# A change to a kernel

A Trainium2 kernel in raw Bass. Each change is traced through the code before it is run; then its result is given, and at the end why.

## The inputs

From the reference program:

~~~python
kernel_name = 'mk_vit_tower_postln_d1_tok_img256_r4_409163'
~~~

The reference program's inputs, by name, type and shape:

~~~text
x: float32 [8, 64, 128, 64]
L0_tok_W: float32 [64, 1152]
L0_ffn_router_w: float32 [8, 64]
L0_ffn_w1: float32 [8, 64, 64]
L0_ffn_b1: float32 [8, 64]
L0_ffn_w2: float32 [8, 64, 64]
L0_ffn_b2: float32 [8, 64]
~~~

## The kernel

This version passes the check below. Parts that the changes do not touch are left out, as marked.

~~~python
import math
from contextlib import ExitStack
import numpy as np
import concourse.bass as bass
from concourse import mybir
F32 = mybir.dt.float32
F16 = mybir.dt.float16
BF16 = mybir.dt.bfloat16
ALU = mybir.AluOpType
ACT = mybir.ActivationFunctionType
AX = mybir.AxisListType
B, C, T, V = 8, 64, 128, 64
PATCH, STRIDE = 16, 8
NP = (T + STRIDE - PATCH) // STRIDE + 1
NM = T // STRIDE
NF = 2 * (PATCH // 2 + 1)
FH = NF // 2
D = 64
E = 8
HALF = STRIDE // 2
BP = B // 2
NT = BP * NP
NTOK = 128 * NT
QC = 1024
NQ = NTOK // QC
PAIRS = NT // 2
BATCHES = ((0, 1), (1, 3), (3, 5), (5, 8))
BATCH_AT = (3, 12, 21)
EARLY = 2
BUSY_AHEAD, BUSY_BEHIND = 14, (4, 6)
LATE_SQUARES = {10: 6, 16: 7}
LATE_HIGHS = {12: 5, 22: 6, 30: 7}
LATE_NORMS = {12: 6, 18: 7}
NS = NQ * NT
NC = NQ * PAIRS
SLOT_BANK = (0, 2)
def slot_of(s):
    return s % 2
def sums_bank(q):
    return 4 + 2 * ((q + 1) % 2)
def sums_part_at(q):
    return 17 if q < NQ - 1 else 3
def batch_of(g):
    return [n for n, (a, b) in enumerate(BATCHES) if a <= g < b][0]
(SUM_HH, LEAST, INV_H, MINUS_MEAN, MEAN8, VAR_H, VAR_S, COV, SUM8, OF_H, OF_S, VAR_OUT, INV_OUT, KAPPA, SHARE, DEN,
 SUM_SS, SUM_HS, NORM, INV, ALPHA, ONE, TWO, VAR) = range(24)
ROWS = 24
NPAIR = E // 2
G = 8
NG = NT // G
TP = G // 2
HID = NPAIR * 128
BLK = TP * 128
PARTS = 3
STEPS = 12
PIECES = [(z, 0, TP) for z in range(NG - 1)] + [(NG - 1, 0, TP // 2), (NG - 1, TP // 2, TP)]
MASKS = 2 * PARTS
XR = 3
XLEN = NM * HALF * V
CONSTS = 128 + HALF * NF + E + D + 1 + G
LATE_CONSTS = MASKS + 128
# ... lines 62 to 91 left out
def tower(nc, x, W, router_w, w1, b1, w2, b2, consts, out):
    ctx = ExitStack()
    with ctx:
        def sb(name, shape, dt):
            return ctx.enter_context(nc.sbuf_tensor(name, shape, dt))
        def sem(name):
            return ctx.enter_context(nc.semaphore(name))
        cst = sb("cst", [128, CONSTS], F32)
        ident = cst[:, 0:128]
        dft = cst[:, 128:128 + HALF * NF].rearrange("p (s g) -> p s g", s=HALF)
        at = 128 + HALF * NF
# ... lines 103 to 105 left out
        minus_half = cst[:, at + D + 1:at + D + 1 + G]
        ident16 = sb("ident16", [128, 128], F16)
        sel = sb("sel", [128, HID], F16)
        cst2 = sb("cst2", [128, LATE_CONSTS], F32)
        part_mask, to_rows = cst2[:, 0:MASKS], cst2[0:E, MASKS:]
# ... lines 111 to 114 left out
        probs = ring[:, 0:8 * QC].rearrange("p (i q) -> p i q", i=8)
        probs_lo = ring[:, 8 * QC:12 * QC].bitcast(F16).rearrange("p (i q) -> p i q", i=8)
        sums = sb("sums", [128, B * (NM + 1) * V], F32)
        prod = sums[:, :].rearrange("p (b m c v) -> p b m c v", b=BP, m=NM + 1, c=2)
        outT = sums[:, 0:NTOK]
        big = sb("big", [128, NTOK], F32)
        hilo, lohi = (big[:, i * NTOK // 2:(i + 1) * NTOK // 2].bitcast(F16) for i in range(2))
        h = sb("h", [128, NT, D], F32)
        f = sb("f", [128, NT, D], F32)
        wraw = f[0:D, 0:NF, :]
        wdft = [h[:, NF * i:NF * i + NF, :].rearrange("p (r f) o -> p r f o", r=2) for i in range(2)]
        wsum = [h[:, 2 * NF + 14 * i:2 * NF + 14 * i + 14, :] for i in range(2)]
        fs = sb("fs", [128, NT, 2 * D], F16)
        sel_f = fs[:, 0:2 * HID // (2 * D), :].rearrange("p j o -> p (j o)").bitcast(F32)
        squares = sb("squares", [128, 2, G, D], F32)
# ... lines 130 to 135 left out
        w1s = sb("w1s", [128, HID], F32)
        routers = sb("routers", [128, 2 * E], F32)
        b2raw = sb("b2raw", [E, D], F32)
        b2f = sb("b2f", [128, 4, D], F32)
# ... lines 140 to 142 left out
        b1s = sb("b1s", [128, NPAIR], F32)
        hT = big[:, 0:NTOK // 2]
        comb = sb("comb", [128, 2, TP, 128], F16)
        combT = sb("combT", [128, 2, BLK], F16)
        late = ring[:, 0:15 * 512].rearrange("p (i t) -> p i t", t=512)
        hid, hidc, yT = late[:, 0:4], late[:, 4:8], late[:, 8:10]
        sq_o = late[:, 13, :].rearrange("p (j o) -> p j o", o=D)
        sq_s, by_s = squares[:, 0], squares[:, 1]
        sq_h = rtmp[:, 0:G, :].rearrange("p (j o) k -> p j (o k)", o=1)
        combine = comb.rearrange("p i j (n k) -> p i (j n) k", n=2)
        ps = ctx.enter_context(nc.psum_tensor("ps", [128, 4096], F32))
        def bank(i, n=1):
            return ps[:, 512 * i:512 * (i + n)]
        def pieces_of(z):
            return [w for w, piece in enumerate(PIECES) if piece[0] == z]
        def result_bank(w):
            return bank(7) if w == NG else bank(5)
        def part_bank(x, b):
            return bank(sums_bank(x) + b) if x < NQ - 1 else bank(5 + b)
        b2_rows = bank(6)[:, 256:256 + D]
        s_cst, s_self, s_wg, s_xe, s_w, s_w1r = (sem(n) for n in ("s_cst", "s_self", "s_wg", "s_xe", "s_w", "s_w1r"))
        s_xb = [sem(f"s_x{i}") for i in range(XR)]
# ... lines 165 to 172 left out
        (s_mean, s_hc, s_hcsq, s_vh, s_at, s_spc, s_spq, s_cr, s_vs, s_cov, s_den, s_n2, s_inv, s_var, s_istd, s_ab, s_scaled, s_of_s, s_ln,
         s_htr, s_htev, s_lg, s_gap, s_route, s_centred, s_tanh, s_comb, s_ctr, s_cev, s_up, s_gelu, s_ex, s_hw, s_dn, s_yev, s_y, s_z,
         s_osq, s_var2, s_istd2, s_fin, s_out) = (sem(n) for n in (
             "s_mean", "s_hc", "s_hcsq", "s_vh", "s_at", "s_spc", "s_spq", "s_cr", "s_vs", "s_cov", "s_den", "s_n2", "s_inv", "s_var",
             "s_istd", "s_ab", "s_scaled", "s_of_s", "s_ln", "s_htr", "s_htev", "s_lg", "s_gap", "s_route", "s_centred", "s_tanh",
             "s_comb", "s_ctr", "s_cev", "s_up", "s_gelu", "s_ex", "s_hw", "s_dn", "s_yev", "s_y", "s_z", "s_osq",
             "s_var2", "s_istd2", "s_fin", "s_out"))
        s_w2c, s_last = sem("s_w2c"), sem("s_last")
        s_ch = [sem(f"s_ch{i}") for i in range(3)]
        block = ctx.enter_context(nc.Block())
        def chained(eng, s, base=0):
            n = [0]
            def then(ins):
                n[0] += 1
                ins.then_inc(s, 1)
                eng.wait_ge(s, base + n[0])
            return then
# ... lines 190 to 192 left out
        def _(sp):
            sp.dma_start(wraw, W.rearrange("o (g c) -> o g c", c=C)).then_inc(s_wg, 16)
            def swapped(i):
                sp.wait_ge(s_hilo[i % 2], 16 * (i // 2 + 1))
                at = slice(1024 * i, 1024 * i + 1024)
                for rows in (0, 64):
                    sp.dma_start(lohi[64 - rows:128 - rows, at], hilo[rows:rows + 64, at]).then_inc(s_lohi[i % 2], 16)
            def transposed(i):
                sp.wait_ge(s_fs, i + 1)
                if i >= 1:
                    swapped(i - 1)
                if i >= 2:
                    sp.wait_ge(s_lohi[i % 2], 32 * (i // 2))
                sp.dma_start_transpose(hilo[:, 1024 * i:1024 * i + 1024].rearrange("p (j t) -> p j t", t=128),
                                       fs[:, G * i:G * i + G, :].rearrange("p j o -> p (j o)")).then_inc(s_hilo[i % 2], 16)
# ... lines 208 to 213 left out
            for half in range(2):
                rows = slice(64 * half, 64 * half + 64)
                sp.dma_start(w1s[rows].rearrange("p (e k) -> p e k", e=E),
                             w1.rearrange("e d k -> d e k")).then_inc(s_w, 16)
                with nc.allow_non_contiguous_dma(reason="512 floats"):
                    sp.dma_start(routers[rows, E * half:E * half + E], router_w.rearrange("e d -> d e")).then_inc(s_w, 16)
                sp.dma_start(w2s[rows], w2[half:E:2].rearrange("i k o -> k i o")).then_inc(s_w1r, 16)
                with nc.allow_non_contiguous_dma(reason="512 floats"):
                    sp.dma_start(b1s[rows], b1[half:E:2].rearrange("i k -> k i")).then_inc(s_w1r, 16)
            for i in range(NG):
                transposed(i)
            swapped(NG - 1)
            for w, (g, p0, p1) in enumerate(PIECES):
                if g < NG - 1:
                    sp.wait_ge(s_fin, w + 1)
                else:
                    sp.wait_ge(s_last, w - NG + 2)
                n0 = g * G % NP
# ... lines 232 to 236 left out
        def _(pool):
            pool.memset(routers[:, :], 0.0).then_inc(s_zero, 1)
            pool.memset(comb[:, :, :, :], 0.0).then_inc(s_zero, 1)
            pool.memset(halves_of[:, :], -0.5).then_inc(s_zero, 1)
            pool.wait_ge(s_xb[1], 16)
            pool.wait_ge(s_xc[1], 16)
            for half in range(2):
                rows = slice(64 * half, 64 * half + 64)
                pool.dma_start(xedge[rows], x[:, :, T - 1, :].rearrange("b c v -> c b v")).then_inc(s_xe, 16)
            pool.dma_start(b2raw[:, :], b2).then_inc(s_b2r, 16)
            pool.wait_ge(s_cst, 16)
            nc.gpsimd.tensor_copy(ident16[:, :], ident).then_inc(s_id16, 1)
            pool.wait_ge(s_self, 32)
            nc.gpsimd.tensor_copy(sel[:, :], sel_f).then_inc(s_id16, 1)
            gt, pool_ts = nc.gpsimd.tensor_tensor, nc.gpsimd.tensor_scalar
            def sl(n):
                return slice(n * G, n * G + G)
            def wide(v):
                return v.unsqueeze(2).to_broadcast([128, G, D])
# ... lines 256 to 263 left out
            def scalars(n):
                a, b = BATCHES[n]
                t = slice(a * G, b * G)
                def row(i):
                    return stat[:, i, t]
                halves = halves_of[:, t]
                pool.wait_ge(s_cov, b)
                pool.wait_ge(s_vh, min(b, NG))
                gt(row(SUM_SS), row(SUM8), row(SUM8), ALU.mult)
                gt(row(SUM_HS), row(SUM8), row(MEAN8), ALU.mult)
# ... lines 274 to 309 left out
            for w, (z, p0, p1) in enumerate(PIECES):
                t = slice(G * z + 2 * p0, G * z + 2 * p1)
                pool.wait_ge(s_var2, w + 1)
                then(pool_ts(stat[:, VAR_OUT, t], stat[:, VAR_OUT, t], 1.0 / D, 1e-5, ALU.mult, ALU.add))
                gt(stat[:, INV_OUT, t], stat[:, VAR_OUT, t], minus_half[:, 0:2 * (p1 - p0)], ALU.pow).then_inc(s_istd2, 1)
                if z < NG - 1:
                    pool.wait_ge(s_istd2, w + 1)
                    gt(h[:, t, :], h[:, t, :], wide(stat[:, INV_OUT, t]), ALU.mult).then_inc(s_fin, 1)
        @block.tensor
        def _(pe):
            mm = nc.tensor.matmul
            pe.wait_ge(s_cst, 16)
            pe.wait_ge(s_wg, 16)
            for g in range(NF):
                for rows in (0, 64):
                    last = mm(ps[rows:rows + 64, 2048 + D * g:2048 + D * g + D], wraw[:, g, :], ident[0:D, 0:D],
                              start=True, stop=True)
            last.then_inc(s_wfold, 1)
            def product(b, q, s):
                return mm(bank(2 * (b % 2) + q).rearrange("p (m v) -> p m v", v=V), weff[:, s, :],
                          xring[:, b % XR, 8 * q:8 * q + 8, s, :], start=(s == 0), stop=(s == HALF - 1))
            def loaded(b):
                pe.wait_ge(s_xb[b % XR], 16 * (b // XR + 1))
                pe.wait_ge(s_xc[b % XR], 16 * (b // XR + 1))
            def kept_busy(n):
                for i in range(n):
                    mm(bank(7)[:, 0:128], ident, ident, start=True, stop=True)
            def first_products():
                for b, s in ((0, 0), (0, 1), (0, 2), (1, 0), (1, 1), (1, 2), (0, 3), (1, 3)):
                    pe.wait_ge(s_weff, s + 1)
                    if s == 0:
                        loaded(b)
                    for q in range(2):
                        last = product(b, q, s)
                    if s == HALF - 1:
                        last.then_inc(s_prod, 1)
                    if b == 0 and s < 2:
                        kept_busy(BUSY_BEHIND[s])
            def products(b):
                loaded(b)
                pe.wait_ge(s_prodev, b - 1)
                for q in range(2):
                    for s in range(HALF):
                        last = product(b, q, s)
                last.then_inc(s_prod, 1)
            def tokens(i):
                bp, n0 = i // 2, 8 * (i % 2)
                pe.wait_ge(s_prodev, 2 * bp + 2)
                pe.wait_ge(s_padev, 1)
                pe.wait_ge(s_b2, 1)
                if i >= 2:
                    pe.wait_ge(s_h, i - 1)
                for k in range(8):
                    for s in range(2):
                        last = mm(bank(4 + i % 2 * 2 + s)[:, 64 * k:64 * k + 64],
                                  prod[64 * s:64 * s + 64, bp, n0 + k + s, :, :].rearrange("p c v -> p (c v)"),
                                  ident[64 * s:64 * s + 64, 64 * s:64 * s + 64], is_transpose=True, start=True, stop=True)
                last.then_inc(s_tr, 1)
            kept_busy(BUSY_AHEAD)
            first_products()
            pe.wait_ge(s_xe, 32)
            pe.wait_ge(s_wpad, 1)
            mm(bank(7).rearrange("p (b v) -> p b v", v=V), wpad[:, :], xedge[:, :, :],
               start=True, stop=True).then_inc(s_pad, 1)
            pe.wait_ge(s_self, 32)
            pe.wait_ge(s_b2r, 16)
            mm(b2_rows, to_rows, b2raw[:, :], start=True, stop=True).then_inc(s_b2c, 1)
            for b in range(2, B):
                products(b)
                if b % 2 == 0:
                    tokens(b - 2)
                    tokens(b - 1)
            highs = (hilo[0:64, :], lohi[64:128, :])
            lows = (lohi[0:64, :], hilo[64:128, :])
            def scores(s):
                k, q0 = s % NT, s // NT * QC
                if s >= 2:
                    pe.wait_ge(s_pr, s - 1)
                for of_k, of_q in ((highs, highs), (highs, lows), (lows, highs)):
                    for m in (0, 64):
                        for r in range(2):
                            last = mm(bank(SLOT_BANK[slot_of(s)] + r)[m:m + 64, :],
                                      of_k[r][:, 128 * k + m:128 * k + m + 64],
                                      of_q[r][:, q0 + 512 * r:q0 + 512 * r + 512],
                                      start=(of_k is highs and of_q is highs), stop=(of_k is lows),
                                      skip_group_check=True)
                last.then_inc(s_sc, 1)
            def high_sums(g, crossed):
                pe.wait_ge(s_pr, 4 * g + 4)
                q = 2 * g // PAIRS
                if g % (PAIRS // 2) == 0 and q >= 2 and not crossed:
                    pe.wait_ge(s_spc, 2 * q - 2)
                    pe.wait_ge(s_cr, 2 * q - 2)
                for s in range(4 * g, 4 * g + 4):
                    for m in (0, 64):
                        for r in range(2):
                            half = 1 - r if crossed else r
                            last = mm(bank(sums_bank(s // NT) + half)[m:m + 64, :], fs[64 * r:64 * r + 64, s % NT, m:m + 64],
                                      probs[64 * r:64 * r + 64, s % 8, :].bitcast(BF16)[:, 1024 * half + 1:
                                                                                       1024 * half + 1024:2],
                                      start=(s % NT == 0 and not crossed), stop=False, skip_group_check=True)
                last.then_inc(s_ph if crossed else s_straight, 1)
            def low_sums(g, crossed):
                pe.wait_ge(s_lo, 4 * g + 4)
                for c in (2 * g, 2 * g + 1):
                    for e in range(2):
                        s = 2 * c + e
                        for r in range(2):
                            half = 1 - r if crossed else r
                            last = mm(bank(sums_bank(s // NT) + half)[64 * e:64 * e + 64, :], fs[64 * r:64 * r + 64, s % NT, 0:64],
                                      probs_lo[64 * r:64 * r + 64, s % 8, 512 * half:512 * half + 512],
                                      start=False, stop=(s % NT >= NT - 2), skip_group_check=True)
                if not crossed:
                    last.then_inc(s_pv, 1)
            def sums_tokens(x, b):
                if b == 0:
                    pe.wait_ge(s_oev, x + 1)
                if x == NQ - 1:
                    pe.wait_ge(s_cev, 1)
                for k in range(4):
                    t = G * x + 4 * b + k
                    last = mm(part_bank(x, b)[:, (D + 1) * k:(D + 1) * (k + 1)], outT[:, 128 * t:128 * t + 128], centred_both,
                              start=True, stop=True)
                last.then_inc(s_at, 1)
            def token_transposes(y):
                pe.wait_ge(s_ln, y + 1)
                if y == 0:
                    pe.wait_ge(s_spc, 2 * NQ - 2)
                    pe.wait_ge(s_cr, 2 * NQ - 2)
                if y >= 1:
                    pe.wait_ge(s_centred, y)
                for p in range(TP):
                    last = mm(bank(7)[:, 128 * p:128 * p + 128],
                              h[:, G * y + 2 * p:G * y + 2 * p + 2, :].rearrange("p j o -> p (j o)"), ident,
                              is_transpose=True, start=True, stop=True)
                last.then_inc(s_htr, 1)
            def router_logits(y):
                pe.wait_ge(s_w, 64)
                pe.wait_ge(s_htev, y + 1)
                for p in range(TP):
                    last = mm(bank(7)[:, 2 * E * p:2 * E * p + 2 * E], hT[:, BLK * y + 128 * p:BLK * y + 128 * p + 128],
                              routers[:, :], start=True, stop=True)
                last.then_inc(s_lg, 1)
            def combine_transposes(y):
                pe.wait_ge(s_comb, y + 1)
                if y >= 1:
                    pe.wait_ge(s_cev, y)
                if y == 1:
                    pe.wait_ge(s_spc, 2 * NQ)
                    pe.wait_ge(s_cr, 2 * NQ)
                for p in range(TP):
                    last = mm(bank(6).bitcast(F16)[:, 128 * p:128 * p + 128], comb[:, y % 2, p, :],
                              ident16[:, :], is_transpose=True, start=True, stop=True)
                last.then_inc(s_ctr, 1)
            def up(u):
                y, i = u // NPAIR, u % NPAIR
                if u >= 1:
                    pe.wait_ge(s_gelu, 2 * u)
                for r in range(2):
                    rows = slice(64 * r, 64 * r + 64)
                    last = mm(bank(r), w1s[rows, 128 * i:128 * i + 128], hT[rows, BLK * y:BLK * y + BLK],
                              start=True, stop=True)
                last.then_inc(s_up, 1)
            def expand(u):
                y, i = u // NPAIR, u % NPAIR
                pe.wait_ge(s_cev, y + 1)
                if u >= 1:
                    pe.wait_ge(s_hw, 2 * u)
                for r in range(2):
                    rows = slice(64 * r, 64 * r + 64)
                    last = mm(bank(2 + r), sel[rows, 128 * i:128 * i + 128], combT[rows, y % 2, :], start=True, stop=True)
                last.then_inc(s_ex, 1)
            def beside(q, t):
                at = t - sums_part_at(q)
                if at == 0:
                    sums_tokens(q - 1, 0)
                if at == 3:
                    sums_tokens(q - 1, 1)
                if q == NQ - 1:
                    if t == 19:
                        token_transposes(0)
                    if t == 21:
                        router_logits(0)
                    if t == 30:
                        token_transposes(1)
                    if t == PAIRS - 1:
                        combine_transposes(0)
                        pe.wait_ge(s_pr, NQ * NT - 1)
                        up(0)
            pe.wait_ge(s_hilo[0], 16)
            pe.wait_ge(s_lohi[0], 32)
            pe.wait_ge(s_prodev, B - 1)
            scores(0)
            tokens(B - 2)
            tokens(B - 1)
            pe.wait_ge(s_prodev, B)
            for c in range(NC + 3):
                t = c % PAIRS
                crossed = c % 2 == 1
                of_high, of_low = c // 2 - 1, c // 2 - 1 if crossed else c // 2 - 2
                if c == NC + 1:
                    pe.wait_ge(s_pr, NS)
                    expand(0)
                if PAIRS < c <= NC:
                    beside((c - 1) // PAIRS, (c - 1) % PAIRS)
                if 0 < c < PAIRS and t % 4 == 0:
                    i = t // 4
                    pe.wait_ge(s_hilo[i % 2], 16 * (i // 2 + 1))
                    pe.wait_ge(s_lohi[i % 2], 32 * (i // 2 + 1))
                if 0 < c < NC:
                    scores(2 * c)
                if c < NC:
                    scores(2 * c + 1)
                if crossed and c >= 3:
                    pe.wait_ge(s_straight, c // 2)
                elif c >= 4:
                    pe.wait_ge(s_ph, c // 2 - 1)
                if c == 2:
                    pe.wait_ge(s_h, NG)
                if of_low >= 0:
                    low_sums(of_low, crossed)
                if 0 <= of_high < NC // 2:
                    high_sums(of_high, crossed)
            pe.wait_ge(s_w2c, 1)
            def down(u):
                y, i = u // NPAIR, u % NPAIR
                if u == 0:
                    pe.wait_ge(s_oev, NQ)
                if i == 0 and y >= 1:
                    pe.wait_ge(s_yev, y)
                pe.wait_ge(s_hw, 2 * u + 2)
                if i == 0:
                    for n in range(2):
                        mm(bank(4)[64 * n:64 * n + 64, :], b2s[:, n, :], combT[:, y % 2, :],
                           start=True, stop=False, skip_group_check=True)
                for n in range(2):
                    last = mm(bank(4)[64 * n:64 * n + 64, :], w2s[:, i, :], hidc[:, (2 * u + n) % 4, :],
                              start=False, stop=(i == NPAIR - 1), skip_group_check=True)
                last.then_inc(s_dn, 1)
            def result(w):
                z, p0, p1 = PIECES[w]
                pe.wait_ge(s_yev, w + 1)
                if w == NG:
                    pe.wait_ge(s_centred, NG)
                elif z >= 1:
                    pe.wait_ge(s_z, z)
                else:
                    pe.wait_ge(s_spc, 2 * NQ)
                    pe.wait_ge(s_cr, 2 * NQ)
                for p in range(p0, p1):
                    last = mm(result_bank(w)[:, 128 * p:128 * p + 128], yT[:, z % 2, 128 * p:128 * p + 128], ident,
                              is_transpose=True, start=True, stop=True)
                last.then_inc(s_y, 1)
            for g in range(NG + 1):
                for i in range(NPAIR):
                    u = NPAIR * g + i
                    if u == 0:
                        up(1)
                    if 2 <= u < NPAIR * NG:
                        up(u)
                    if 1 <= u < NPAIR * NG:
                        expand(u)
                    if 1 <= u <= NPAIR * NG:
                        down(u - 1)
                    if i == 0 and g + 1 < NG:
                        router_logits(g + 1)
                    if g == 0 and i < 2:
                        sums_tokens(NQ - 1, i)
                    if i == 1 and g >= 1:
                        for w in pieces_of(g - 1):
                            result(w)
                    if i == 2 and g + 2 < NG:
                        token_transposes(g + 2)
                    if i == 3 and g + 1 < NG:
                        combine_transposes(g + 1)
        @block.scalar
        def _(act):
            a = nc.scalar.activation
            act.dma_start(cst[:, :], consts[:, 0:CONSTS]).then_inc(s_cst, 16)
            def load(b):
                act.dma_start(xring[64:128, b % XR, :, :, :].rearrange("p m s v -> p m (s v)"),
                              x_h[b, 1]).then_inc(s_xc[b % XR], 16)
            for b in range(XR):
                load(b)
            act.dma_start(sel_f, consts[:, CONSTS:CONSTS + HID]).then_inc(s_self, 16)
            act.dma_start(cst2[:, :], consts[:, CONSTS + HID:]).then_inc(s_self, 16)
            act.wait_ge(s_cst, 16)
            a(rsmall[:, 7, 0:1], ident[:, 0:1], ACT.Copy)
            def h_squares(i):
                act.wait_ge(s_h, i + 1)
                if i >= 2:
                    act.wait_ge(s_ss, i - 1)
                a(squares[:, i % 2], h[:, G * i:G * i + G, :], ACT.Square).then_inc(s_sqf, 1)
            def high_of_f(i):
                act.wait_ge(s_f, i + 1)
                a(fs[:, G * i:G * i + G, 0:D], f[:, G * i:G * i + G, :], ACT.Copy).then_inc(s_fhi, 1)
            for b in range(B):
                act.wait_ge(s_prod, b + 1)
                if b + XR < B:
                    load(b + XR)
                a(prod[:, b // 2, 0:NM, b % 2, :], bank(2 * (b % 2), 2).rearrange("p (m v) -> p m v", v=V),
                  ACT.Copy).then_inc(s_prodev, 1)
                if b == 1:
                    act.wait_ge(s_pad, 1)
                    a(prod[:, :, NM, :, :], bank(7).rearrange("p (b c v) -> p b c v", c=2, v=V),
                      ACT.Copy).then_inc(s_padev, 1)
                if b >= 2 and b % 2 == 0:
                    h_squares(b - 2)
                    if b >= 3:
                        high_of_f(b - 3)
                    h_squares(b - 1)
                if b >= 3 and b % 2 == 1:
                    high_of_f(b - 3)
            def sl(n):
                return slice(n * G, n * G + G)
            def centred_squared(i):
                act.wait_ge(s_hc, i + 1)
                if i >= 1:
                    act.wait_ge(s_vh, i)
                a(sq_h, h[:, sl(i), :], ACT.Square).then_inc(s_hcsq, 1)
            def part(x, b):
                return part_bank(x, b)[:, 0:4 * (D + 1)].rearrange("p (k o) -> p k o", o=D + 1)[:, :, 0:D]
            def sums_copied(x, b):
                act.wait_ge(s_at, 2 * x + b + 1)
                if x == 0 and b == 0:
                    act.wait_ge(s_fs, NG)
                a(f[:, G * x + 4 * b:G * x + 4 * b + 4, :], part(x, b), ACT.Copy).then_inc(s_spc, 1)
            def sums_squared(x, b):
                if x == 0 and b == 0:
                    act.wait_ge(s_ss, NG)
                if x >= 1:
                    act.wait_ge(s_vs, x)
                act.wait_ge(s_spc, 2 * x + b + 1)
                t = slice(G * x + 4 * b, G * x + 4 * b + 4)
                a(sq_s[:, 4 * b:4 * b + 4, :], f[:, t, :], ACT.Square).then_inc(s_spq, 1)
            def sums_scaled(y, j0, j1):
                if j0 == 0:
                    act.wait_ge(s_ab, batch_of(y) + 1)
                    act.wait_ge(s_spc, 2 * y + 2)
                    act.wait_ge(s_cov, y + 1)
                for j in range(G * y + j0, G * y + j1):
                    last = a(f[:, j, :], f[:, j, :], ACT.Copy, scale=stat[:, OF_S, j:j + 1])
                if j1 == G:
                    last.then_inc(s_of_s, 1)
            def transposed_out(y):
                act.wait_ge(s_htr, y + 1)
                a(hT[:, BLK * y:BLK * y + BLK], bank(7), ACT.Copy).then_inc(s_htev, 1)
            def gap_tanh(q):
                act.wait_ge(s_gap, q + 1)
                if q >= 1:
                    act.wait_ge(s_route, STEPS * q)
                a(rsmall[:, 3, :], rsmall[:, 2, :], ACT.Tanh, scale=0.5)
                a(rsmall[:, 5, :], rsmall[:, 2, :], ACT.Tanh, scale=-0.5).then_inc(s_tanh, 1)
            def combine_out(g):
                act.wait_ge(s_ctr, g + 1)
                if g >= 2:
                    act.wait_ge(s_dn, 4 * (g - 1))
                a(combT[:, g % 2, :], bank(6).bitcast(F16)[:, 0:BLK], ACT.Copy).then_inc(s_cev, 1)
            def result_out(w):
                z, p0, p1 = PIECES[w]
                act.wait_ge(s_dn, 4 * z + 4)
                if z == 0:
                    act.wait_ge(s_ph, NC // 2)
                    act.wait_ge(s_lo, NS)
                if z >= 2:
                    act.wait_ge(s_y, z - 1)
                a(yT[:, z % 2, 128 * p0:128 * p1], bank(4)[:, 128 * p0:128 * p1], ACT.Copy).then_inc(s_yev, 1)
            def out_squares(w):
                z, p0, p1 = PIECES[w]
                act.wait_ge(s_z, w + 1)
                a(sq_o[:, 2 * p0:2 * p1, :], h[:, G * z + 2 * p0:G * z + 2 * p1, :], ACT.Square).then_inc(s_osq, 1)
            def gelu(u, r):
                act.wait_ge(s_up, u + 1)
                if u >= 2:
                    act.wait_ge(s_hw, 2 * u + r - 3)
                a(hid[:, (2 * u + r) % 4, :], bank(r), ACT.Gelu, bias=b1s[:, u % 4:u % 4 + 1]).then_inc(s_gelu, 1)
            def beside(q, t):
                if q <= NG // 2:
                    if t in (6, 13):
                        centred_squared(2 * q - 2 + t // 13)
                at = t - sums_part_at(q)
                if at in (1, 4):
                    sums_copied(q - 1, at // 4)
                if at in (2, 5):
                    sums_squared(q - 1, at // 4)
                if q == NQ - 1:
                    if 14 <= t <= 17:
                        sums_scaled(0, 2 * t - 28, 2 * t - 26)
                    if t == 20:
                        transposed_out(0)
                    if 24 <= t <= 27:
                        sums_scaled(1, 2 * t - 48, 2 * t - 46)
                    if t == 25:
                        gap_tanh(0)
                    if t == PAIRS - 1:
                        a(rsmall[:, 7, 0:1], ident[:, 0:1], ACT.Gelu)
                        combine_out(0)
            for s in range(NS):
                q, k = s // NT, s % NT
                if s in LATE_SQUARES:
                    h_squares(LATE_SQUARES[s])
                if s in LATE_HIGHS:
                    high_of_f(LATE_HIGHS[s])
                act.wait_ge(s_sc, s + 1)
                if s >= 8:
                    act.wait_ge(s_ph, s // 4 - 1)
                    act.wait_ge(s_lo, s - 7)
                a(probs[:, s % 8, :], bank(SLOT_BANK[slot_of(s)], 2), ACT.Exp,
                  accum_out=rowsum[:, s:s + 1]).then_inc(s_pr, 1)
                if q >= 1 and k % 2:
                    beside(q, k // 2)
            act.wait_ge(s_w1r, 64)
            act.wait_ge(s_ph, NC // 2 - 1)
            act.wait_ge(s_lo, NS - 4)
            for g in range(NG + 1):
                for i in range(NPAIR):
                    u, y, q, z = NPAIR * g + i, g + 2, g + 1, g - 1
                    if u < NPAIR * NG:
                        gelu(u, 0)
                        gelu(u, 1)
                    if u == 0:
                        transposed_out(1)
                    if i == 0 and z >= 0:
                        for w in pieces_of(z):
                            result_out(w)
                    if g == 0 and i in (1, 2):
                        sums_copied(NQ - 1, i - 1)
                        sums_squared(NQ - 1, i - 1)
                    if i < 2 and y < NG:
                        sums_scaled(y, 4 * i, 4 * i + 4)
                    if i == 2 and q < NG:
                        gap_tanh(q)
                    if i == 2 and y < NG:
                        transposed_out(y)
                    if i == 3 and q < NG:
                        combine_out(q)
                    if i == 3 and z >= NG - 2:
                        for w in pieces_of(z):
                            out_squares(w)
                    if i == 0 and 0 <= z - 1 < NG - 2:
                        for w in pieces_of(z - 1):
                            out_squares(w)
        @block.vector
        def _(dve):
            tt, ts, cp, red = nc.vector.tensor_tensor, nc.vector.tensor_scalar, nc.vector.tensor_copy, nc.vector.tensor_reduce
            stt = nc.vector.scalar_tensor_tensor
            def wide(v, n, d=D):
                return v.unsqueeze(2).to_broadcast([128, n, d])
            dve.wait_ge(s_wfold, 1)
            raw = ps[:, 2048:2048 + NF * D].rearrange("p (r f o) -> p r f o", r=2, o=D)
            def folded(ins, n):
                ins.then_inc(s_fold, 1)
                dve.wait_ge(s_fold, n)
            for s in range(HALF):
                taps = dft[:, s, :].rearrange("p (r f) -> p r f", r=2).unsqueeze(3).to_broadcast([128, 2, FH, D])
                w, v = wdft[s % 2], wsum[s % 2]
                folded(tt(w, raw, taps, ALU.mult), 5 * s + 1)
                folded(tt(v[:, 0:FH], w[:, 0], w[:, 1], ALU.add), 5 * s + 2)
                folded(tt(v[:, FH:FH + 4], v[:, 0:4], v[:, 4:8], ALU.add), 5 * s + 3)
                folded(tt(v[:, 0:2], v[:, FH:FH + 2], v[:, FH + 2:FH + 4], ALU.add), 5 * s + 4)
                folded(tt(v[:, 2], v[:, 0], v[:, 8], ALU.add), 5 * s + 5)
                tt(weff[:, s, 0:D], v[:, 2], v[:, 1], ALU.add)
                tt(weff[:, s, D:2 * D], v[:, 2], v[:, 1], ALU.subtract).then_inc(s_weff, 1)
            dve.wait_ge(s_weff, HALF)
            red(wpad[:, :], weff[:, :, :].rearrange("p s k -> p k s"), AX.X, ALU.add).then_inc(s_wpad, 1)
            then = chained(dve, s_ch[0])
            dve.wait_ge(s_self, 32)
            dve.wait_ge(s_b2c, 1)
            then(cp(b2f[:, 0, :], b2_rows))
            then(red(rsmall[:, 5, 0:1], b2f[:, 0, :], AX.X, ALU.add))
            then(ts(rsmall[:, 6, 0:1], rsmall[:, 5, 0:1], -1.0 / D, None, ALU.mult))
            then(ts(b2f[:, 0, :], b2f[:, 0, :], rsmall[:, 6, 0:1], None, ALU.add))
            for part in range(PARTS):
                then(cp(b2p[:, part, :], b2f[:, part, :]))
                if part + 1 < PARTS:
                    then(tt(b2f[:, part + 1, :], b2f[:, part, :], b2p[:, part, :], ALU.subtract))
            for n in range(2):
# ... lines 787 to 791 left out
            def tokens_out(i):
                dve.wait_ge(s_tr, i + 1)
                red(h[:, 8 * i:8 * i + 8, :], bank(4 + i % 2 * 2, 2).rearrange("p (s n o) -> p n o s", s=2, o=D),
                    AX.X, ALU.add).then_inc(s_h, 1)
            def norms(i):
                sl = slice(G * i, G * i + G)
                dve.wait_ge(s_sqf, i + 1)
                then(red(stat[:, SUM_HH, sl], squares[:, i % 2], AX.X, ALU.add))
                ts(stat[:, LEAST, sl], stat[:, SUM_HH, sl], 1e-24, None, ALU.max).then_inc(s_ss, 1)
# ... lines 801 to 805 left out
            def low_part(s):
                dve.wait_ge(s_pr, s + 1)
                if s >= 8:
                    dve.wait_ge(s_pv, s // 4 - 1)
                tt(probs_lo[:, s % 8, :], probs[:, s % 8, :], probs[:, s % 8, :].bitcast(BF16)[:, 1:2 * QC:2],
                   ALU.subtract).then_inc(s_lo, 1)
            def sums_out(q):
                dve.wait_ge(s_pv, (q + 1) * PAIRS // 2)
                cp(outT[:, q * QC:q * QC + QC], bank(sums_bank(q), 2)).then_inc(s_oev, 1)
            then = chained(dve, s_ch[1])
            def sl(n):
                return slice(n * G, n * G + G)
            def mean(i):
                if i == 0:
                    dve.wait_ge(s_f, NG)
                then(red(stat[:, SUM8, sl(i)], h[:, sl(i), :], AX.X, ALU.add))
                ts(stat[:, MEAN8, sl(i)], stat[:, SUM8, sl(i)], 8.0 / D, None, ALU.mult)
                ts(stat[:, MINUS_MEAN, sl(i)], stat[:, SUM8, sl(i)], -1.0 / D, None, ALU.mult).then_inc(s_mean, 1)
            def centred(i):
                dve.wait_ge(s_mean, i + 1)
                tt(h[:, sl(i), :], h[:, sl(i), :], wide(stat[:, MINUS_MEAN, sl(i)], G), ALU.add).then_inc(s_hc, 1)
            def token_variance(i):
                dve.wait_ge(s_hcsq, i + 1)
                red(stat[:, VAR_H, sl(i)], sq_h, AX.X, ALU.add).then_inc(s_vh, 1)
            def sums_crossed(x, b):
                t = slice(G * x + 4 * b, G * x + 4 * b + 4)
                dve.wait_ge(s_spc, 2 * x + b + 1)
                dve.wait_ge(s_hc, x + 1)
                if x >= 1:
                    dve.wait_ge(s_cov, x)
                part = part_bank(x, b)[:, 0:4 * (D + 1)].rearrange("p (k o) -> p k o", o=D + 1)
                cp(stat[:, SUM8, t].unsqueeze(2), part[:, :, D:D + 1])
                tt(by_s[:, 4 * b:4 * b + 4, :], h[:, t, :], f[:, t, :], ALU.mult).then_inc(s_cr, 1)
            def sums_variance(x):
                dve.wait_ge(s_spq, 2 * x + 2)
                red(stat[:, VAR_S, sl(x)], sq_s, AX.X, ALU.add).then_inc(s_vs, 1)
            def covariance(x):
                dve.wait_ge(s_cr, 2 * x + 2)
                red(stat[:, COV, sl(x)], by_s, AX.X, ALU.add).then_inc(s_cov, 1)
            def denominators(n):
                t = slice(BATCHES[n][0] * G, BATCHES[n][1] * G)
                then(red(stat[:, DEN, t], rowsum[:, :].rearrange("p (q k) -> p k q", q=NQ)[:, t, :], AX.X, ALU.add))
                nc.vector.reciprocal(stat[:, DEN, t], stat[:, DEN, t]).then_inc(s_den, 1)
            def scaled(y):
                dve.wait_ge(s_ab, batch_of(y) + 1)
                tt(h[:, sl(y), :], h[:, sl(y), :], wide(stat[:, OF_H, sl(y)], G), ALU.mult).then_inc(s_scaled, 1)
            def normed(y):
                dve.wait_ge(s_scaled, y + 1)
                dve.wait_ge(s_of_s, y + 1)
                tt(h[:, sl(y), :], h[:, sl(y), :], f[:, sl(y), :], ALU.add).then_inc(s_ln, 1)
            def w2_centred():
                dve.wait_ge(s_w1r, 64)
                then(red(rsmall[:, 5, 0:NPAIR], w2s[:, :, :], AX.X, ALU.add))
                then(ts(rsmall[:, 6, 0:NPAIR], rsmall[:, 5, 0:NPAIR], -1.0 / D, None, ALU.mult))
                tt(w2s[:, :, :], w2s[:, :, :], wide(rsmall[:, 6, 0:NPAIR], NPAIR), ALU.add).then_inc(s_w2c, 1)
            def final_variance(w):
                z, p0, p1 = PIECES[w]
                t = slice(G * z + 2 * p0, G * z + 2 * p1)
                dve.wait_ge(s_osq, w + 1)
                red(stat[:, VAR_OUT, t], sq_o[:, 2 * p0:2 * p1, :], AX.X, ALU.add).then_inc(s_var2, 1)
            def last_scaled(w):
                z, p0, p1 = PIECES[w]
                t = slice(G * z + 2 * p0, G * z + 2 * p1)
                dve.wait_ge(s_istd2, w + 1)
                tt(h[:, t, :], h[:, t, :], wide(stat[:, INV_OUT, t], 2 * (p1 - p0)), ALU.mult).then_inc(s_last, 1)
            def by_tile(v):
                return v.rearrange("p (t e) -> p t e", e=E)
            def R(i):
                return by_tile(rtmp[:, i, :])
            def of_tile(i):
                return wide(rsmall[:, i, :], G, E)
            numbers = enum.unsqueeze(1).to_broadcast([128, G, E])
            NEEDS = {1: 0, 2: 1, 3: 2, 4: 3, 5: 4, 6: 5, 7: 6, 8: 7, 9: 2, 10: 9, 11: 10, 12: 11}
            def logits_out(y):
                dve.wait_ge(s_lg, y + 1)
                logits = by_tile(bank(7)[:, 0:G * E])
                then(red(rsmall[:, 0, :], logits, AX.X, ALU.max))
                tt(R(0), logits, of_tile(0), ALU.subtract).then_inc(s_centred, 1)
            def route(y, step):
                copies = combine[:, y % 2, :, 0:2 * E * PARTS].rearrange("p j (c e) -> p j c e", e=2 * E)
                high, low = copies[:, :, :, 0:E], copies[:, :, :, E:2 * E]
                if step in NEEDS:
                    dve.wait_ge(s_route, STEPS * y + NEEDS[step] + 1)
                else:
                    dve.wait_ge(s_centred, y + 1)
                if step == 0:
                    stt(R(2), R(0), 0.0, numbers, ALU.is_equal, ALU.mult).then_inc(s_route, 1)
                if step == 1:
                    red(rsmall[:, 1, :], R(2), AX.X, ALU.min).then_inc(s_route, 1)
                if step == 2:
                    tt(R(3), numbers, of_tile(1), ALU.is_equal).then_inc(s_route, 1)
# ... lines 897 to 904 left out
                if step == 6:
                    red(rsmall[:, 4, :], R(6), AX.X, ALU.min).then_inc(s_route, 1)
                if step == 7:
                    tt(R(7), numbers, of_tile(4), ALU.is_equal).then_inc(s_route, 1)
# ... lines 909 to 921 left out
            def weigh(u, r):
                dve.wait_ge(s_gelu, 2 * u + r + 1)
                dve.wait_ge(s_ex, u + 1)
                if u >= 2:
                    dve.wait_ge(s_dn, u - 1)
                i = (2 * u + r) % 4
                tt(hidc[:, i, :], hid[:, i, :], bank(2 + r), ALU.mult).then_inc(s_hw, 1)
            def result_added(w):
                z, p0, p1 = PIECES[w]
                t = slice(G * z + 2 * p0, G * z + 2 * p1)
                dve.wait_ge(s_y, w + 1)
                stt(h[:, t, :], h[:, t, :], 2.0, result_bank(w)[:, 128 * p0:128 * p1].rearrange("p (j o) -> p j o", o=D),
                    ALU.mult, ALU.add).then_inc(s_z, 1)
            EARLY_STEPS = {22: (0,), 23: (1, 2), 24: (3, 4), 25: (5,), 26: (6, 7), 27: (8, 9, 10), 28: (11,), 29: (12,)}
            STEPS_OF = ((0, 1, 2, 3), (4, 5, 6), (7, 8, 9, 10, 11, 12), ())
# ... lines 937 to 978 left out
            for g in range(NG + 1):
                for i in range(NPAIR):
# ... lines 981 to 1002 left out
                    if i == 1 and y < NG:
                        normed(y)
                    if 0 <= z and i == (2 if z >= NG - 2 else 3):
                        for w in pieces_of(z):
                            result_added(w)
# ... lines 1008 to 1014 left out
_INS = ["x", "L0_tok_W", "L0_ffn_router_w", "L0_ffn_w1", "L0_ffn_b1", "L0_ffn_w2", "L0_ffn_b2"]
def kernel(**inputs):
# ... lines 1017 to 1022 left out
    for name in _INS:
        a = _np.ascontiguousarray(inputs[name])
        arrays[f"in_{name}_dram"] = a
        args.append(nc.dram_tensor(f"in_{name}_dram", a.shape, _mybir.dt.from_np(a.dtype), kind="ExternalInput").ap())
    c = constants()
    arrays["consts_dram"] = c
    args.append(nc.dram_tensor("consts_dram", c.shape, _mybir.dt.from_np(c.dtype), kind="ExternalInput").ap())
    args.append(nc.dram_tensor("out_dram", (B, V * NP, D), _mybir.dt.float32, kind="ExternalOutput").ap())
# ... lines 1031 to 1034 left out
~~~

## The check

Each version is built for the chip and then run in the instruction-level simulator with its race detector on. The run must end, and the outputs must be finite and agree with the reference within bounds. A version can fail by a data race, a semaphore race, a deadlock, NaN or inf, wrong values, a read of memory that it has not written, or a refusal by the build. The simulator fills memory that was never written with NaN and refuses most reads of bytes that still belong to an earlier tile. The race detector takes semaphore waits and drains, with what follows from them, as order. Queue order serves between TensorE's matmuls and transposes, except in the row-tile case below; on another engine it does not order a compute instruction's write after an earlier compute instruction's read, whatever the distance. It also counts as data races, when nothing orders them, two engines on one PSUM bank and 32-partition quadrant, reads included; two matmuls from different row tiles of one tiling mode into one bank and quadrant; and two Pool instructions in which different Q7 cores both read or both write the same 16 partitions, the cores being counted from each operand's start partition. A wait on an engine's compute instruction covers its earlier compute instructions. Most reads of SBUF or PSUM bytes last written under another tensor's name are refused, padding included.

## Change 1, to the kernel above

~~~diff
--- before.py
+++ after.py
@@ -438,7 +438,15 @@
                     pe.wait_ge(s_cr, 2 * NQ - 2)
                 if y >= 1:
                     pe.wait_ge(s_centred, y)
-                for p in range(TP):
+                if y >= 3:
+                    pe.wait_ge(s_cev, y - 1)
+                    for p in range(TP):
+                        for r in range(2):
+                            rows = slice(64 * r, 64 * r + 64)
+                            last = mm(bank(6 + r)[:, 64 * p:64 * p + 64],
+                                      h[rows, G * y + 2 * p:G * y + 2 * p + 2, :].rearrange("p j o -> p (j o)"),
+                                      ident[rows, rows], is_transpose=True, start=True, stop=True)
+                for p in range(TP if y < 3 else 0):
                     last = mm(bank(7)[:, 128 * p:128 * p + 128],
                               h[:, G * y + 2 * p:G * y + 2 * p + 2, :].rearrange("p j o -> p (j o)"), ident,
                               is_transpose=True, start=True, stop=True)
@@ -447,19 +455,24 @@
                 pe.wait_ge(s_w, 64)
                 pe.wait_ge(s_htev, y + 1)
                 for p in range(TP):
-                    last = mm(bank(7)[:, 2 * E * p:2 * E * p + 2 * E], hT[:, BLK * y + 128 * p:BLK * y + 128 * p + 128],
-                              routers[:, :], start=True, stop=True)
+                    for m in range(2):
+                        t = BLK * y + 128 * p + 64 * m
+                        last = mm(bank(7)[64 * m:64 * m + 64, 2 * E * p:2 * E * p + 2 * E], hT[:, t:t + 64],
+                                  routers[:, :], start=True, stop=True)
                 last.then_inc(s_lg, 1)
             def combine_transposes(y):
                 pe.wait_ge(s_comb, y + 1)
                 if y >= 1:
                     pe.wait_ge(s_cev, y)
+                if y >= 2:
+                    pe.wait_ge(s_htev, min(y + 2, NG))
                 if y == 1:
                     pe.wait_ge(s_spc, 2 * NQ)
                     pe.wait_ge(s_cr, 2 * NQ)
                 for p in range(TP):
-                    last = mm(bank(6).bitcast(F16)[:, 128 * p:128 * p + 128], comb[:, y % 2, p, :],
-                              ident16[:, :], is_transpose=True, start=True, stop=True)
+                    for m in range(2):
+                        last = mm(bank(6).bitcast(F16)[64 * m:64 * m + 64, 128 * p:128 * p + 128],
+                                  comb[:, y % 2, p, 64 * m:64 * m + 64], ident16[:, :], is_transpose=True, start=True, stop=True)
                 last.then_inc(s_ctr, 1)
             def up(u):
                 y, i = u // NPAIR, u % NPAIR
@@ -653,7 +666,11 @@
                     last.then_inc(s_of_s, 1)
             def transposed_out(y):
                 act.wait_ge(s_htr, y + 1)
-                a(hT[:, BLK * y:BLK * y + BLK], bank(7), ACT.Copy).then_inc(s_htev, 1)
+                if y < 3:
+                    a(hT[:, BLK * y:BLK * y + BLK], bank(7), ACT.Copy).then_inc(s_htev, 1)
+                else:
+                    a(hT[:, BLK * y:BLK * y + BLK].rearrange("p (k r t) -> p k r t", k=TP, r=2),
+                      bank(6, 2).rearrange("p (r k t) -> p k r t", r=2, t=64)[:, 0:TP], ACT.Copy).then_inc(s_htev, 1)
             def gap_tanh(q):
                 act.wait_ge(s_gap, q + 1)
                 if q >= 1:
~~~

### Trace

1. Hunks in order.
 - `token_transposes(y)`: for y >= 3, a new wait `s_cev >= y-1`, then eight transposes with K=64, with row half r going to bank 6+r, columns 64p..64p+63. For y < 3 the old bank 7 loop stays.
 - `router_logits(y)`: each p is split into two 64-token matmuls writing bank 7 partitions 64m..64m+63.
 - `combine_transposes(y)`: a new wait `s_htev >= min(y+2, NG)` for y >= 2, and each F16 transpose into bank 6 is split into two column halves.
 - `transposed_out(y)`: for y >= 3, it reads banks 6 and 7 through a 4-D view into `hT`.

 Constants: NP=16, NT=64, NTOK=8192, NQ=8, NG=8, TP=4, BLK=512, PAIRS=32.

2. Operand shapes of the new token transposes. The stationary operand `h[rows, G*y+2p : +2, :]` is [64,128], the moving operand `ident[rows, rows]` is [64,64], and the output is [128,64]. For r=1 both SBUF operands start at partition 64, so the row tile agrees with them. The passing `tokens` issues the same form: a 64-partition source, a 64x64 identity block at the same partitions, an F32 [128,64] output and `is_transpose=True`. The dtype stays F32. Legal.

3. Do two row tiles meet in one bank? With p=0: r=0 writes bank 6 columns 0..63 and r=1 writes bank 7 columns 0..63. With p=3: columns 192..255 of each. Bank 6 receives only row tile 0 and bank 7 only row tile 64 within this mode. The Trainium skill's PSUM page makes software responsible for different row tiles sharing a bank; here `bank(6 + r)` separates them. The closing line is that index.

4. Does `transposed_out` put columns in the right place? `bank(6, 2)` has 1024 columns; with r=2 and t=64, k is 8. The slice `[:, 0:TP]` is applied after the rearrangement to `p k r t`, so it cuts k to 4, not r. Source element (k,r,t) is at column 512r+64k+t, which is bank 6+r, column 64k+t, as written. The destination `(k r t)` puts it at BLK*y+128k+64r+t. Token row 64r+t of pair k used to land at column 128k+64r+t. Same layout; both shapes are [128,4,2,64]. All 256 columns read in each bank are written, so no stale column is reached. Three free dimensions and a two-bank span are ordinary; the `Exp` activation also spans two banks.

5. Who else holds bank 6 when `token_transposes(3)` starts? It is called with g=1, i=2, since `g + 2` is y. Earlier bank 6 writers on PE in the same g/i loop: `sums_tokens(7, 1)` at g=0, i=1 (part_bank(7,1)=bank(6)), then `combine_transposes(1)` at g=0, i=3. The latter waits `s_spc >= 16` and `s_cr >= 16`, which covers the ACT and DVE reads of the partial sums. The new wait is `s_cev >= 2`, meaning `combine_out(0)` and `combine_out(1)` have finished. General case: y=g+2, the last combine issued is number g=y-2, and its copy makes `s_cev` y-1. For y=7 (g=5): the last combine is 5, and the wait is 6. The count is exact, so the ACT read of bank 6 is over.

6. And bank 7 at that moment? `pe.wait_ge(s_centred, y)` still precedes the branch; for y=3 it covers `logits_out(2)`, whose final `tt` increments `s_centred` after both of its reads. `router_logits(3)` comes at g=2, i=0 and waits `s_htev >= 4`. Bank 7's later user `result(8)` waits `s_centred >= 8`. Ordered on both sides.

7. Can `combine_transposes` overwrite bank 6 before ACT copies the token half? At g=1, i=3, combine 2 follows token transposes 3. Wait: `s_htev >= min(4, 8)=4`, which is the copy of y=3. At g=5: combine 6, wait 8, copy of y=7. At g=6: combine 7, wait min(9,8)=8, and no new token transposes exist. Combine 0 and 1 have no such wait, and the transposes alongside them (y <= 2) use bank 7 only. The wait closes the WAR and the bank conflict between ACT reading and PE writing.

8. Do the new waits form a cycle? In ACT's iteration g, `transposed_out(g+2)` stands at i=2 and `combine_out(g+1)` at i=3. The PE's combine g+1 needs ACT to get past i=2 of the same g. Before `transposed_out(g+2)`, ACT needs `gelu(4g+2)` (PE `up(4g+2)`, issued earlier in that trip), `gap_tanh(g+1)` and `s_htr`. PE has already issued `token_transposes(g+2)` at i=2. The gap is fed by the routing of logits issued at i=0; the `route` lines that increment `s_gap` are partly left out, but combine g+1 already waited for `s_comb` of the same routing, so nothing later on PE is newly required. The `s_cev >= g+1` wait names `combine_out(g)`, on ACT in trip g-1 with its transposes issued there. No cycle follows.

9. Are these waits single-source? `s_htev` is incremented only by `transposed_out` and `s_cev` only by `combine_out`, both on ACT in order. Both branches of `transposed_out` add exactly 1, so the totals stay 8. `s_htr` rises once per y, for y >= 3 on the last of eight matmuls; the Trainium skill's TensorE page says matmuls complete in program order, including row-tiled ones, so r=0's work is covered.

10. Router split. For p, m: t = BLK*y+128p+64m, stationary `hT[:, t:t+64]` is [128,64], moving `routers` is [128,16], output partitions 64m..64m+63, columns 16p..16p+15. Token 64m+j gets its own dot product, as before. K stays 128, so there is one row tile; the halves are column tiles on disjoint quadrants, which the PSUM page allows in one bank. `down` uses the same [128,64] form at partitions 64n. `start=True` clears bits only, and nothing accumulates here. All 64 columns x 128 partitions read by `logits_out` are written.

11. Combine split. Stationary `comb[:, y%2, p, 64m:64m+64]` is [128,64], moving `ident16` is [128,128], output [64,128] at partition 64m. Output row 64m+j equals comb column 64m+j, so `combT` is unchanged. Runs of 128 F16 elements start on 4-byte boundaries, the case in which the PSUM page says paired 2-byte transposes land correctly. F16 output matches F16 input.

12. Mixed modes in bank 6: row-tiled token transposes and full-K combine transposes alternate, but each side is separated by a completion wait (steps 5 and 7), so queue order is not relied on. `result` for w < 8 uses bank 5, `down` bank 4, `expand` banks 2 and 3, `up` banks 0 and 1; none touches 6.

13. Weighing: no fault followed. The riskiest access is the token half written to bank 6 between two combines; `pe.wait_ge(s_cev, y - 1)` and `pe.wait_ge(s_htev, min(y + 2, NG))` close it on both sides. The remaining doubt is a builder rule on the column-split F16 transpose. The forecast is a pass.

Verdict before the run: it passes the check (chance of passing: 90 in 100).

### Result

The version passed the check.

## Why change 1 passed

A near version failed with a data race:

~~~text
PsumBankConflict: PSUM bank conflict (core 0): PE WRITE(ps) and the earlier Activation READ(ps) both use PSUM bank 6, partitions 0-31, and nothing orders them: the earlier instruction is Activation instruction #624 and engine PE is only synchronized with Activation instructions through #621.
Prior Instruction I-17367 : ACT Activation wait:S[s_at]>=16 out=[dt.float32@f_set+3840:[[4096, 128], [1, 256]]] in=[dt.float32@ps_set+3072:[[4096, 128], [65, 4], [1, 64]], 0, 1, 0] func=ActivationFunctionType.Copy  update:S[s_spc]++1
[cut]
~~~

From that version to this one:

~~~diff
--- before.py
+++ after.py
@@ -439,5 +439,5 @@
                 if y >= 1:
                     pe.wait_ge(s_centred, y)
-                if y >= 2:
+                if y >= 3:
                     pe.wait_ge(s_cev, y - 1)
                     for p in range(TP):
@@ -447,5 +447,5 @@
                                       h[rows, G * y + 2 * p:G * y + 2 * p + 2, :].rearrange("p j o -> p (j o)"),
                                       ident[rows, rows], is_transpose=True, start=True, stop=True)
-                for p in range(TP if y < 2 else 0):
+                for p in range(TP if y < 3 else 0):
                     last = mm(bank(7)[:, 128 * p:128 * p + 128],
                               h[:, G * y + 2 * p:G * y + 2 * p + 2, :].rearrange("p j o -> p (j o)"), ident,
@@ -465,5 +465,5 @@
                 if y >= 1:
                     pe.wait_ge(s_cev, y)
-                if y >= 1:
+                if y >= 2:
                     pe.wait_ge(s_htev, min(y + 2, NG))
                 if y == 1:
@@ -667,5 +667,5 @@
             def transposed_out(y):
                 act.wait_ge(s_htr, y + 1)
-                if y < 2:
+                if y < 3:
                     a(hT[:, BLK * y:BLK * y + BLK], bank(7), ACT.Copy).then_inc(s_htev, 1)
                 else:
~~~

The weakest place is the first use of bank 6 by the row-split token transposes. `sums_tokens(NQ - 1, 1)` writes bank 6 at g=0, i=1, and its readers are ACT's `sums_copied(7, 1)` and DVE's `sums_crossed(7, 1)`. With `if y >= 3`, the first split call is at g=1, i=2, after `combine_transposes(1)` at g=0, i=3. There `pe.wait_ge(s_spc, 2 * NQ)` and `pe.wait_ge(s_cr, 2 * NQ)` require 16 and 16, so both reads are over.

The near version split from y=2, at g=0, i=2, ahead of those waits. Its `s_cev >= 1` covers only `combine_out(0)`, which ACT runs in the score loop. The message's reader waits `S[s_at]>=16`, reads `ps_set+3072` (6 x 512, bank 6) and writes `f_set+3840` (token 60 x 64): it is `sums_copied(7, 1)`. The PE write is not printed; likely it is `token_transposes(2)`, with PE synchronized only through #621, short of #624.

Later trips are kept by `pe.wait_ge(s_cev, y - 1)` before the split and `pe.wait_ge(s_htev, min(y + 2, NG))` before the next combine. The rule, in the message and on the skill's PSUM page, is that two engines on one bank and quadrant must be ordered, reads included.

The trace in hindsight. Step 5 decided it: it found the partial sums in bank 6 and the waits of 16 on `s_spc` and `s_cr` in `combine_transposes(1)`, before the split for y=3. Step 7 closed the other side: combine 2 waits for 4, combines 6 and 7 for 8. Step 13 names only the `s_cev` and `s_htev` lines; the near run's conflict is the read that step 5 closes. Step 8 rests partly on `route` lines left out, and the pass settles that no deadlock arises in the simulator. The pass also settles step 13's doubt about a builder rule on the column-split F16 transpose. A chip run is not run.

To carry over. When a loop's PSUM output is moved into a bank that other phases use, find the first trip on which it is moved and list every engine's earlier reader of that bank; check that the waits on those readers come before that trip, not one call later.
